# A change to a kernel

A Trainium2 kernel in raw Bass. Each change is traced through the code before it is run; then its result is given, and at the end why.

## The inputs

From the reference program:

~~~python
kernel_name = 'mk_xattn_ffn_d4_seqx_r8_df6a52'
~~~

The reference program's inputs, by name, type and shape:

~~~text
x: float32 [8, 56, 256]
ctx_2048: float32 [8, 1500, 256]
itok_BxS_0_1023: int32 [8, 56]
mask_BxS2_bk0: bool [8, 1500]
mask_BxS2_ff1: float32 [8, 1500]
L0_xattn_W_kvc: float32 [256, 64]
L0_xattn_W_dq: float32 [256, 96]
L0_xattn_W_uq: float32 [96, 2048]
L0_xattn_W_qr: float32 [96, 1024]
L0_xattn_W_uk: float32 [64, 2048]
L0_xattn_W_kr: float32 [64, 64]
L0_xattn_W_uv: float32 [64, 2048]
L0_xattn_W_o: float32 [2048, 256]
L0_ffn_W1: float32 [1024, 256]
L0_ffn_W2: float32 [256, 1024]
L1_ffn_gate_w: float32 [16, 256]
L1_ffn_expert_gate_up: float32 [16, 352, 256]
L1_ffn_expert_down: float32 [16, 256, 176]
L1_ffn_shared_gate_up: float32 [1408, 256]
L1_ffn_shared_down: float32 [256, 704]
L1_ffn_shared_gate_vec: float32 [1, 256]
L2_xattn_Wq: float32 [256, 256]
L2_xattn_bq: float32 [256]
L2_xattn_Wk: float32 [256, 256]
L2_xattn_bk: float32 [256]
L2_xattn_Wv: float32 [256, 256]
L2_xattn_bv: float32 [256]
L2_xattn_Wqf: float32 [64, 16]
L2_xattn_Wkf: float32 [64, 16]
L2_xattn_Wo: float32 [256, 256]
L2_xattn_bo: float32 [256]
L2_ffn_w_gate: float32 [704, 256]
L2_ffn_w_up: float32 [704, 256]
L2_ffn_w_down: float32 [256, 704]
L2_ffn_up_reorder_index: int32 [256]
L2_ffn_down_reorder_index: int32 [704]
L3_xattn_Wq: float32 [256, 2048]
L3_xattn_Wk: float32 [256, 2048]
L3_xattn_Wv: float32 [256, 2048]
L3_xattn_Wo: float32 [2048, 256]
L3_ffn_gate_w: float32 [256, 8]
L3_ffn_w_gate_up: float32 [8, 256, 1024]
L3_ffn_w_down: float32 [8, 512, 256]
L3_ffn_shared_gate_up: float32 [256, 1024]
L3_ffn_shared_down: float32 [512, 256]
~~~

## The kernel

This version passes the check below. Parts that the changes do not touch are left out, as marked.

~~~python
from contextlib import ExitStack
import numpy as np
import concourse.bass as bass
from concourse import mybir
F32 = mybir.dt.float32
BF16 = mybir.dt.bfloat16
I32 = mybir.dt.int32
U32 = mybir.dt.uint32
U8 = mybir.dt.uint8
ACT = mybir.ActivationFunctionType
ALU = mybir.AluOpType
AXIS = mybir.AxisListType
REDUCE = bass.bass_isa.ReduceOp
P = 128
B, S, D = 8, 56, 256
SP = 64
# ... lines 17 to 20 left out
LK = 1500
# ... lines 22 to 26 left out
DMA = 16
class InOrder:
    def __init__(self, eng, sem, n=0):
        self.eng, self.sem, self.n, self.base = eng, sem, n, 0
    def __call__(self, ins):
        ins.then_inc(self.sem, 1)
        self.n += 1
        self.eng.wait_ge(self.sem, self.base + self.n)
    def loop(self, i, first, per_turn):
        self.base, self.n = first + i * per_turn, 0
# ... lines 37 to 42 stand in the diff
        def sb(name, shape, dt=F32):
            return ctx.enter_context(nc.sbuf_tensor(name, shape, dt))
        self.x_rows = sb("x_rows", [P, PAIRS, D])
        self.xn_rows = sb("xn_rows", [P, PAIRS, D])
        self.xn_cols = sb("xn_cols", [P, DC, T])
        self.ident = sb("ident", [P, P])
        self.idle = sb("idle", [P, 512], BF16)
        self.bn = sb("bn", [P, PAIRS, 6])
        self.mean_var = sb("mean_var", [P, PAIRS, 2])
        self.var_eps = sb("var_eps", [P, PAIRS])
        self.rstd = sb("rstd", [P, PAIRS])
        self.minus_half = sb("minus_half", [P, PAIRS])
        self.psum = ctx.enter_context(nc.psum_tensor("psum", [P, 8, 512], F32))
        self.stage_sems = []
        self.const_ready = self.sem("const_ready")
        self.dve_step = self.sem("dve_step")
        self.act_step = self.sem("act_step")
        self.pool_step = self.sem("pool_step")
        self.ln_stats = self.sem("ln_stats")
        self.ln_rstd = self.sem("ln_rstd")
        self.ln_rows = self.sem("ln_rows")
        self.ln_turned = self.sem("ln_turned")
        self.ln_cols = self.sem("ln_cols")
        self.fp8_order_in = self.sem("fp8_order_in")
        self.fp8_down_in = self.sem("fp8_down_in")
        self.fp8_rows_in = self.sem("fp8_rows_in")
        self.fp8_exponents = self.sem("fp8_exponents")
        self.fp8_rounded = self.sem("fp8_rounded")
        self.keep_sems()
        self.norms = 0
        self.turn_of = {}
        self.dve_n = self.act_n = self.pool_n = 0
    def sem(self, name):
        self.stage_sems.append(self.nc.alloc_semaphore(name=name))
        return self.stage_sems[-1]
    def keep_sems(self):
        self.stage_sems = []
    def retire_sems(self):
        self.nc.clear_and_free_semaphores(self.stage_sems)
        self.nc.all_engine_barrier()
        self.stage_sems = []
    def open_memory_inputs(self, ctx):
        def sb(name, shape):
            return ctx.enter_context(self.nc.sbuf_tensor("c_" + name, shape, F32))
        self.ctx_t = sb("ctx_t", [P, 2, DC, LK])
        self.w_all = sb("w_all", [P, 3, FG])
# ... lines 89 to 92 left out
        def parts(name, shape):
            return tuple(ctx.enter_context(self.nc.sbuf_tensor(f"c_{name}_{k}", shape, F32R)) for k in ("hi", "lo"))
# ... lines 95 to 104 left out
    def first_context_hi(self, act):
        act.sem_inc(self.t_hi_ready, AHEAD)
# ... lines 107 to 112 left out
    def first_context_lo(self, dve):
        dve.sem_inc(self.t_lo_ready, AHEAD)
# ... lines 115 to 122 left out
        dram = self.dram
# ... lines 124 to 131 left out
    def open_kv_sums(self, ctx):
        self.kv_sums = ctx.enter_context(self.nc.sbuf_tensor("kv_sums", [P, B, 8, 34], F32))
# ... lines 134 to 147 left out
    def ln_vector(self, dve, link, k):
# ... lines 149 to 154 left out
        dve.tensor_scalar(self.var_eps[:, :], self.mean_var[:, :, 1], EPS, None,
                          ALU.add).then_inc(self.ln_stats, 1)
# ... lines 157 to 160 left out
    def ln_pool(self, pool, k):
        pool.wait_ge(self.ln_stats, k + 1)
        pool.tensor_tensor(self.rstd[:, :], self.var_eps[:, :], self.minus_half[:, :],
                           ALU.pow).then_inc(self.ln_rstd, 1)
    def keep_busy(self, pe, n, bank=5):
# ... lines 166 to 180 left out
def hinted_loop(eng, first, end):
    return eng.bass.Fori(first, end, 1, engines=(eng.engine,), hint_back_edge=True)
def unpad(cols):
    return cols.rearrange("p (b s) -> p b s", b=B)[:, :, 0:S]
def packed(cols):
    return cols.rearrange("p (b s) -> p b s", b=B)
# ... lines 187 to 194 stand in the diff
        def _(act):
            write(act, 0)
# ... lines 197 to 200 left out
H, HD = 16, 128
KVC, QC, R = 64, 96, 64
WIN = 9
GQ = 14
GROUPS = S // GQ
GR = GQ * WIN
HH = H // 2
ROW0 = GQ * HH
def window_attention(core):
    nc, dram, ps = core.nc, core.dram, core.psum
    k_ln = core.new_norm()
    dve0, Z = core.dve_n, AHEAD
    scale = 1.0 / float(np.sqrt(np.float32(HD + R)))
    ctx = ExitStack()
    with ctx:
        def sb(name, shape, dt=F32):
            return ctx.enter_context(nc.sbuf_tensor(name, shape, dt))
# ... lines 218 to 235 left out
        seg_k = sb("seg_k", [GR, B * GROUPS], I32)
        seg_r = sb("seg_r", [ROW0, B * GROUPS], I32)
        win_k = sb("win_k", [GR, 1])
        seq_row = sb("seq_row", [GR, B * GROUPS])
        win_r = sb("win_r", [ROW0, WIN])
        diag = sb("diag", [ROW0, GR])
# ... lines 242 to 260 left out
        sem = core.sem
# ... lines 262 to 264 left out
        idx_in = sem("w_idx_in")
# ... lines 266 to 292 left out
        lat_mm = sem("w_lat_mm")
# ... lines 294 to 300 stand in the diff
                eng.dma_start(core.x_rows[k * SP:k * SP + S, b // 2, :], dram["x"][b]).then_inc(x_loaded, DMA)
        @block.sync
        def _(sp):
            sp.dma_start(core.ident[:, :], dram["c_ident"]).then_inc(core.const_ready, DMA)
            load_rows(sp, 1)
            sp.dma_start(w_kvc_t[:, :], dram["w_kvc_t"]).then_inc(fold_in, DMA)
            sp.dma_start(w_kr2[:, :], dram["w_kr2"]).then_inc(fold_in, DMA)
            sp.dma_start(w_dq[:, :, :], dram["w_dq"]).then_inc(down_in, DMA)
            sp.dma_start(w_key[:, :, 0:KVC], dram["w_kvc"]).then_inc(fold_in, DMA)
            for dst, src in ((w_qr, "w_qr"), (rope_q, "c_rope_q")):
                sp.dma_start(dst[:, :, :], dram[src]).then_inc(query_in, DMA)
            for dst, src in ((seg_k, "seg_k"), (win_k, "c_win_k"), (seq_row, "c_seq_row"),
                             (seg_r, "seg_r"), (win_r, "c_win_r"), (diag, "c_diag")):
                sp.dma_start(dst[:, :], dram[src]).then_inc(idx_in, DMA)
            for dst, src in ((w_uv_t, "w_uv_t"), (w_o, "w_o")):
                sp.dma_start(dst[:, :, :], dram[src]).then_inc(out_in, DMA)
        @block.gpsimd
        def _(pool):
            pool.wait_ge(halves, 1)
            core.ln_pool(pool, k_ln)
            pool.sem_inc(q_staged, Z)
# ... lines 322 to 341 left out
        def _(pe):
            for x in (got_turned, key_mm, val_mm, score_mm, prob_turned, lat_mm):
                pe.sem_inc(x, Z)
# ... lines 345 to 444 left out
            def output(i):
# ... lines 446 to 449 left out
                if i % 2:
                    ins.then_inc(out_mm, 1)
# ... lines 452 to 477 left out
        def _(act):
            load_rows(act, 0)
            for dst, src in ((w_uq_t, "w_uq_t"), (w_uk_t, "w_uk_t")):
                act.dma_start(dst[:, :, :], dram[src]).then_inc(absorb_in, DMA)
            for x in (got_t_ready, key_latent, val_ready, exped, prob_t_ready):
                act.sem_inc(x, Z)
# ... lines 484 to 553 left out
        def _(dve):
            link = InOrder(dve, core.dve_step, dve0)
            for x in (key_ready, score_sb, maxed, normed, lat_ready):
                dve.sem_inc(x, Z)
# ... lines 558 to 563 left out
            dve.wait_ge(idx_in, DMA * 6)
            link(dve.tensor_scalar(row_f[:, :], seg_k[:, :], win_k[:, 0:1], 0.0, ALU.add, ALU.max))
            link(dve.tensor_scalar(row_c[:, :], row_f[:, :], float(LK - 1), None, ALU.min))
            dve.tensor_tensor(rows_at[:, :], row_c[:, :], seq_row[:, :], ALU.add).then_inc(rows_known, 1)
# ... lines 568 to 609 left out
            def scored(b):
# ... lines 611 to 615 left out
                dve.scalar_tensor_tensor(scores[:, b % 2, :, :], ps[0:ROW0, 5:7, 0:gt], scale,
                                         mask[:, b * GROUPS:(b + 1) * GROUPS, :].rearrange("p g r -> p (g r)")
                                         .unsqueeze(1).to_broadcast([ROW0, 2, gt]),
                                         ALU.mult, ALU.add).then_inc(score_sb, 1)
# ... lines 620 to 629 left out
            def mixed(b):
                dve.wait_ge(lat_mm, Z + b + 1)
                dst = lat[:, :, b * SP:b * SP + S].rearrange("p j (g q) -> p g j q", g=GROUPS)
                dve.tensor_copy(dst, ps[:, 7, 0:GROUPS * ROW0].rearrange("p (g j q) -> p g j q", g=GROUPS, q=GQ)) \
# ... lines 634 to 646 left out
            for a in range(2):
                dve.wait_ge(out_mm, a + 1)
                link(dve.tensor_tensor(core.x_rows[:, 2 * a:2 * a + 2, :].rearrange("p i d -> p (i d)"),
                                       core.x_rows[:, 2 * a:2 * a + 2, :].rearrange("p i d -> p (i d)"),
# ... lines 651 to 656 stand in the diff
QMIN, QMAX = -32768.0, 32767.0
ROUND = 1.5 * 2.0 ** 23
def lookup_ffn(core):
    nc, dram, ps = core.nc, core.dram, core.psum
    k_ln = core.new_norm()
    dve0 = core.dve_n
    ctx = ExitStack()
    with ctx:
        def sb(name, shape, dt=F32):
            return ctx.enter_context(nc.sbuf_tensor(name, shape, dt))
        w1 = sb("f_w1", [P, DC, FF0])
        w2 = sb("f_w2", [P, FT0, D])
        tenths = sb("f_tenths", [P, 2, TOK])
        act_t = sb("f_act_t", [P, FT0, T])
# ... lines 671 to 679 stand in the diff
        @block.gpsimd
        def _(pool):
            core.ln_pool(pool, k_ln)
        @block.tensor
        def _(pe):
            core.ln_tensor(pe, k_ln)
            pe.wait_ge(core.ln_cols, core.cols_ready(k_ln))
            pe.wait_ge(w_in, 2 * DMA)
            for f in range(FT0):
# ... lines 689 to 692 left out
                                    start=(c == 0), stop=(c == DC - 1))
                ins.then_inc(up_mm, 1)
            pe.wait_ge(acted, FT0)
            for i in range(PAIRS):
                for f in range(FT0):
                    ins = pe.matmul(ps[:, 6 + i // 2, (i % 2) * D:(i % 2 + 1) * D],
                                    act_t[:, f, i * P:(i + 1) * P], w2[:, f, :],
                                    start=(f == 0), stop=(f == FT0 - 1))
                if i % 2:
                    ins.then_inc(out_mm, 1)
        @block.scalar
# ... lines 704 to 711 left out
        def _(dve):
            link = InOrder(dve, core.dve_step, dve0)
            core.ln_vector(dve, link, k_ln)
            link(dve.memset(act_t[:, :, :], 0.0))
            for f in range(FT0):
                dve.wait_ge(up_mm, f + 1)
# ... lines 718 to 721 left out
                link(dve.tensor_scalar(t, t, QMAX, ROUND, ALU.min, ALU.add))
                dve.tensor_scalar(t, t, ROUND, None, ALU.subtract).then_inc(rounded, 1)
            core.first_context_lo(dve)
            for a in range(2):
                dve.wait_ge(out_mm, a + 1)
                rows = core.x_rows[:, 2 * a:2 * a + 2, :].rearrange("p i d -> p (i d)")
# ... lines 728 to 733 stand in the diff
QUAD = 32
# ... lines 735 to 744 left out
def memory_attention_and_features(core):
    nc, dram, ps = core.nc, core.dram, core.psum
    k_ln = core.new_norm()
    dve0, pool0, Z = core.dve_n, core.pool_n, AHEAD
    fp8 = core.fp8_weights
    ctx = ExitStack()
    with ctx:
        def sb(name, shape, dt=F32):
            return ctx.enter_context(nc.sbuf_tensor("c_" + name, shape, dt))
# ... lines 754 to 778 left out
        sem = core.sem
        t_in = core.memory_t_in
        names = ("r_in", "mask_in", "scored", "q_staged",
                 "score_mm", "maxed", "mask_read", "exped", "turned", "turned_sb", "out_mm", "added",
                 "kt_mm", "k_hi_ready", "k_lo_ready", "v_mm", "v_sb",
                 "feat_mm", "feat_act", "key_summed", "sum_mm", "sum_sb", "sum_turned", "sum_kept")
        (r_in, mask_in, scored, q_staged,
         score_mm, maxed, mask_read, exped, turned, turned_sb, out_mm, added,
         kt_mm, k_hi_ready, k_lo_ready, v_mm, v_sb,
         feat_mm, feat_act, key_summed, sum_mm, sum_sb, sum_turned, sum_kept) = (
            sem("c_" + n) for n in names)
        t_hi_ready, t_lo_ready, w_lo_ready = core.t_hi_ready, core.t_lo_ready, core.memory_w_lo
        weights = core.memory_w_splits()
# ... lines 792 to 800 stand in the diff
            for k in range(2):
                sp.dma_start(ctx_r[:, k, :, :], dram["ctx_r"][k]).then_inc(r_in, DMA)
            fp8.load(sp)
            with sp.Fori(1, PAIRS) as n:
# ... lines 805 to 813 left out
                sp.wait_ge(out_mm, Z + n)
# ... lines 815 to 817 left out
        def _(pool):
            core.ln_pool(pool, k_ln)
            pool.sem_inc(q_staged, Z)
# ... lines 821 to 831 left out
        def _(pe):
            for s in (score_mm, turned, out_mm, kt_mm, v_mm, feat_mm, sum_mm, sum_turned):
                pe.sem_inc(s, Z)
# ... lines 835 to 861 left out
            def mix(n):
# ... lines 863 to 868 left out
                ins.then_inc(out_mm, 1)
# ... lines 870 to 939 left out
            def turn_sums(b):
# ... lines 941 to 944 left out
                ins.then_inc(sum_turned, 1)
# ... lines 946 to 969 left out
        def _(act):
            for s in (exped, turned_sb, k_hi_ready, feat_act, sum_sb):
                act.sem_inc(s, Z)
# ... lines 973 to 1002 left out
            def keep_sums(b):
                act.wait_ge(sum_mm, Z + (ROUNDS + 1) * (b + 1))
                act.wait_ge(sum_turned, Z + b)
# ... lines 1006 to 1019 left out
        def _(dve):
            link = InOrder(dve, core.dve_step, dve0)
            for s in (maxed, mask_read, added, k_lo_ready, v_sb, key_summed, sum_kept):
                dve.sem_inc(s, Z)
# ... lines 1024 to 1029 left out
            def mask_scores(n):
# ... lines 1031 to 1038 left out
                dve.scalar_tensor_tensor(prob[:, :].rearrange("p (m n) -> p m n", m=3), ps[:, 0:3, 0:KN],
                                         1.0 / 16.0, mask_add.rearrange("p (m n) -> p m n", m=3),
                                         ALU.mult, ALU.add).then_inc(scored, 1)
# ... lines 1042 to 1044 left out
            def add_out(n):
# ... lines 1046 to 1048 left out
                dve.wait_ge(out_mm, Z + n + 1)
                row = core.x_rows[:, n, :]
                dve.scalar_tensor_tensor(row, ps[:, 2, 0:D], inv[:, 0:1], row,
                                         ALU.mult, ALU.add).then_inc(added, 1)
# ... lines 1053 to 1070 left out
            def keep_kv(b):
                dve.wait_ge(sum_turned, Z + b + 1)
                kv = ps[:, 3, 0:2 * P].rearrange("p (h w) -> p h w", w=QUAD)
                k = ps[:, 3, 2 * P:4 * P].rearrange("p (h w) -> p h w", w=QUAD)
                dst = kv_sums[:, b, :, :]
# ... lines 1076 to 1079 left out
                dve.tensor_copy(dst[hi, :, 2 * HD2 + 1], k[hi, :, 0]).then_inc(sum_kept, 1)
            def sequence(b, each_tile=None):
# ... lines 1082 to 1084 left out
                for e in range(6):
                    dve.wait_ge(k_hi_ready, Z + 6 * b + e + 1)
                    at = slice((e % 3) * KN, (e % 3 + 1) * KN)
                    dve.scalar_tensor_tensor(k_lo[:, e // 3, at], ps[:, 4 + e % 3, 0:KN],
                                             b_k[:, e // 3:e // 3 + 1], k_hi[:, e // 3, at].bitcast(F32),
                                             ALU.add, ALU.subtract).then_inc(k_lo_ready, 1)
# ... lines 1091 to 1094 left out
                for u in range(ROUNDS):
# ... lines 1096 to 1107 left out
                    for x in range(2):
# ... lines 1109 to 1114 left out
                        else:
                            dve.wait_ge(key_summed, Z + KT * b + t + x)
                            dve.scalar_tensor_tensor(feat_sum[:, :, :], feat[:, u % 2, x, :, :],
                                                     mask_now[:, t + x:t + x + 1], feat_sum[:, :, :],
                                                     ALU.mult, ALU.add).then_inc(key_summed, 1)
                        if each_tile:
                            each_tile(t + x)
            for b in range(B):
# ... lines 1123 to 1128 left out
                    add_out(n)
                elif n + 1 < PAIRS:
# ... lines 1131 to 1136 stand in the diff
    dve0 = core.dve_n
    ctx = ExitStack()
    with ctx:
        def sb(name, shape, dt=F32):
            return ctx.enter_context(nc.sbuf_tensor("l_" + name, shape, dt))
        w_q = sb("w_q", [P, DC, D])
        w_o = sb("w_o", [P, DC, D])
        w_qf = sb("w_qf", [P, FG])
        b_q = sb("b_q", [P, 2])
        b_v = sb("b_v", [P, D])
        b_o = sb("b_o", [P, D])
        q_t = sb("q_t", [P, 2, T])
        feat_t = sb("feat_t", [P, HP, T])
        den = sb("den", [P, PAIRS, NH2])
        vals = sb("vals", [P, PAIRS, D])
        bias = sb("bias", [P, PAIRS, D])
        vals_t = sb("vals_t", [P, DC, T])
        sem = core.sem
        w_in, q_mm, q_sb, feat_mm, feat_sb, att_mm, divided, turned, turned_sb, out_mm = (sem("l_" + n) for n in (
# ... lines 1156 to 1164 stand in the diff
            sp.dma_start(b_o[:, :], dram["l_b_o"].partition_broadcast(P)).then_inc(w_in, DMA)
        n_in = DMA * (len(loads) + 2)
        @block.gpsimd
        def _(pool):
            core.ln_pool(pool, k_ln)
        @block.tensor
        def _(pe):
            core.keep_busy(pe, 11)
            core.ln_tensor(pe, k_ln)
            pe.wait_ge(core.ln_cols, core.cols_ready(k_ln))
            pe.wait_ge(w_in, n_in)
            for g in range(2):
# ... lines 1177 to 1199 left out
                                       core.ident[:, :])
            ins.then_inc(turned, 1)
            pe.wait_ge(turned_sb, DC)
            for i in range(PAIRS):
                for c in range(DC):
                    ins = pe.matmul(ps[:, 6 + i // 2, (i % 2) * D:(i % 2 + 1) * D],
                                    vals_t[:, c, i * P:(i + 1) * P], w_o[:, c, :],
                                    start=(c == 0), stop=(c == DC - 1))
                if i % 2:
                    ins.then_inc(out_mm, 1)
            core.keep_busy(pe, 8)
        @block.scalar
        def _(act):
            core.ln_scalar(act, k_ln)
            act.wait_ge(w_in, n_in)
            for g in range(2):
                act.wait_ge(q_mm, g + 1)
                act.activation(q_t[:, g, :], ps[:, 2 + g, :], ACT.Identity, bias=b_q[:, g:g + 1]) \
# ... lines 1218 to 1222 left out
            for c in range(DC):
                act.copy(vals_t[:, c, :], ps[:, 4 + c, :]).then_inc(turned_sb, 1)
        @block.vector
        def _(dve):
            link = InOrder(dve, core.dve_step, dve0)
            core.ln_vector(dve, link, k_ln)
            dve.wait_ge(w_in, n_in)
            for i in range(PAIRS):
# ... lines 1231 to 1238 left out
                link(dve.tensor_tensor(vals[:, i, :].rearrange("p (h e) -> p h e", h=HP),
                                       bias[:, i, :].rearrange("p (h e) -> p h e", h=HP),
                                       got[:, :, 0:2 * HD2], ALU.add))
                link(dve.tensor_scalar(den[:, i, :], den[:, i, :], 1e-8, None, ALU.add))
# ... lines 1243 to 1245 left out
            for i in range(PAIRS):
                link(dve.tensor_tensor(core.x_rows[:, i, :], core.x_rows[:, i, :], b_o[:, :], ALU.add))
            for a in range(2):
                dve.wait_ge(out_mm, a + 1)
                rows = core.x_rows[:, 2 * a:2 * a + 2, :].rearrange("p i d -> p (i d)")
# ... lines 1251 to 1256 stand in the diff
GLOBAL_DIV = 448.0 * 6.0
# ... lines 1258 to 1261 left out
def fp8_scales(eng, link, peak, scale, inv):
    link(eng.tensor_scalar(scale, peak, 1.0 / FP8_MAX, 1e-30, ALU.mult, ALU.max))
    link(eng.reciprocal(inv, scale))
class Fp8Weights:
    def __init__(self, core, ctx):
        def sb(name, shape, dt=F32):
            return ctx.enter_context(core.nc.sbuf_tensor("q_" + name, shape, dt))
        self.core = core
        self.order = sb("order", [P, FT2], I32)
        self.rows = sb("w_rows", [P, 2, FT2, D])
        self.down = sb("wd_rows", [P, DC, FF2])
        self.peak = sb("peak", [P, FP8_TILES])
        self.scale = sb("w_scale", [P, FP8_TILES])
        self.inv = sb("w_inv", [P, FP8_TILES])
        self.rows_hi = sb("w_rows_hi", [P, 2, FT2, D], F32R)
        self.down_hi = sb("wd_rows_hi", [P, DC, FF2], F32R)
    def load(self, sp):
        core = self.core
# ... lines 1280 to 1282 left out
        core = self.core
        pool.wait_ge(core.fp8_order_in, DMA)
        for k, src in enumerate(("q_w_gate", "q_w_up")):
# ... lines 1286 to 1304 left out
        core = self.core
# ... lines 1306 to 1314 left out
def quantised_ffn(core):
    nc, dram, ps = core.nc, core.dram, core.psum
    k_ln = core.new_norm(turned=False)
    dve0, pool0 = core.dve_n, core.pool_n
    ctx = ExitStack()
    with ctx:
        def sb(name, shape, dt=F32):
            return ctx.enter_context(nc.sbuf_tensor("q_" + name, shape, dt))
        fp8 = core.fp8_weights
        w_parts = (fp8.rows_hi[:, :, :, :].bitcast(F32), fp8.rows[:, :, :, :])
# ... lines 1325 to 1344 left out
        sem = core.sem
        (w_turned, w_cols_ready, peak_known, peak_all, x_quant, x_turned,
         x_cols_ready, up_mm, silued, hid_ready, peak2_known, peak2_all, hid_quant, hid_turned, hid_cols_ready,
         out_mm, row_scales) = (sem("q_" + n) for n in (
# ... lines 1349 to 1355 stand in the diff
            core.ln_pool(pool, k_ln)
# ... lines 1357 to 1361 left out
        def _(pe):
# ... lines 1363 to 1374 left out
            for f in range(FT2):
                w = min(P, FF2 - f * P)
                pe.wait_ge(w_cols_ready, n - 5)
                for m, part in enumerate(wd_parts):
                    for c in range(DC):
                        ins = pe.transpose(ps[0:w, 2 + n % 6, m * D + c * P:m * D + (c + 1) * P],
                                           part[:, c, f * P:f * P + w], core.ident[:, :])
                ins.then_inc(w_turned, 1)
                n += 1
            core.keep_busy(pe, 24, bank=0)
            for i in range(PAIRS):
                pe.wait_ge(x_quant, i + 1)
                for c in range(DC):
# ... lines 1388 to 1391 left out
            for i in range(PAIRS):
# ... lines 1393 to 1402 left out
                ins.then_inc(up_mm, 1)
            pe.wait_ge(hid_ready, PAIRS)
            core.keep_busy(pe, 22)
            for i in range(PAIRS):
# ... lines 1407 to 1421 left out
                if i % 2:
                    ins.then_inc(out_mm, 1)
            core.keep_busy(pe, 8)
        @block.scalar
        def _(act):
# ... lines 1427 to 1444 left out
            for i in range(PAIRS):
                act.wait_ge(up_mm, i + 1)
                if i >= 2:
                    act.wait_ge(hid_ready, i - 1)
                act.activation(silu[:, i % 2, :].rearrange("p (a n) -> p a n", a=2),
                               ps[:, 4 * (i % 2):4 * (i % 2) + 2, 0:half], ACT.Silu,
                               scale=x_scale[:, i:i + 1]).then_inc(silued, 1)
# ... lines 1452 to 1460 left out
        def _(dve):
# ... lines 1462 to 1490 left out
            for i in range(PAIRS):
                dve.wait_ge(silued, i + 1)
# ... lines 1493 to 1501 left out
            for i in range(PAIRS):
# ... lines 1503 to 1505 left out
                link(dve.tensor_tensor(hid[:, i, :], hid[:, i, :], unit[:, :], ALU.add))
# ... lines 1507 to 1509 left out
            for i in range(PAIRS):
                dve.wait_ge(out_mm, i // 2 + 1)
                row = core.x_rows[:, i, :]
                ins = dve.scalar_tensor_tensor(row, ps[:, 6 + i // 2, (i % 2) * D:(i % 2 + 1) * D],
                                               hid_scale[:, i:i + 1], row, ALU.mult, ALU.add)
                if i % 2:
# ... lines 1516 to 1521 stand in the diff
    nc, dram, ps = core.nc, core.dram, core.psum
    k_ln = core.new_norm()
    dve0, Z = core.dve_n, AHEAD
    ctx = ExitStack()
    with ctx:
        def sb(name, shape, dt=F32):
            return ctx.enter_context(nc.sbuf_tensor("a_" + name, shape, dt))
# ... lines 1529 to 1531 left out
        q_all = sb("q_all", [P, DC, B, H * S])
# ... lines 1533 to 1555 left out
        sem = core.sem
        w_in = [sem(f"a_w_in{s}") for s in range(WS)]
        names = ("raw_in", "t_hi_ready", "t_lo_ready", "r_hi_ready", "r_lo_ready", "head_mm",
# ... lines 1559 to 1561 left out
                 "out_mm", "half_mm",
                 "cleared")
        (raw_in, t_hi_ready, t_lo_ready, r_hi_ready, r_lo_ready, head_mm,
# ... lines 1565 to 1567 left out
         out_mm, half_mm,
         cleared) = (
            sem("a_" + n) for n in names)
        turns = H // WS
        scale = 1.0 / float(np.sqrt(HD))
        raw_t = raw[:, 0:DC * LK].rearrange("p (c k) -> p c k", c=DC)
        raw_r = raw[0:KP, :].rearrange("p (t d) -> p t d", t=KT)
# ... lines 1575 to 1583 stand in the diff
                sp.wait_ge(r_hi_ready, Z + 3 * b)
                sp.wait_ge(r_lo_ready, Z + 3 * b)
# ... lines 1586 to 1602 left out
            sp.wait_ge(w_lo_ready, Z + H)
            for s in range(WS):
                weights(H + s, s)
            with sp.Fori(1, turns) as i:
                for s in range(WS):
                    sp.wait_ge(w_lo_ready, Z + H + (i - 1) * WS + s + 1)
                    weights((turns + i) * WS + s, s)
        @block.gpsimd
        def _(pool):
            core.ln_pool(pool, k_ln)
            pool.sem_inc(q_staged, Z)
            def stage(i, x):
# ... lines 1615 to 1619 left out
            pool.wait_ge(fold_sb, Z + H)
# ... lines 1621 to 1626 left out
        def _(pe):
            for x in (head_mm, fold_mm, score_mm, turned, mix_mm, mix_turned, v_mm, out_mm):
                pe.sem_inc(x, Z)
# ... lines 1630 to 1719 left out
            for x in range(2):
                if x == 1:
                    pe.wait_ge(fold_sb, Z + H)
# ... lines 1723 to 1732 left out
            def value(n, s):
                pe.wait_ge(w_lo_ready, Z + H + n + 1)
# ... lines 1735 to 1741 left out
            def output(n, s):
                pe.wait_ge(v_lo_ready, Z + n + 1)
                pe.wait_ge(w_lo_ready, Z + H + n + 1)
# ... lines 1745 to 1751 left out
                ins.then_inc(out_mm, 1)
# ... lines 1753 to 1758 left out
        def _(act):
            for x in (w_hi_ready, head_hi_ready, v_hi_ready, exped, q_hi_ready, t_hi_ready, r_hi_ready, p_hi_ready,
                      mix_kept):
                act.sem_inc(x, Z)
# ... lines 1763 to 1770 left out
            def split_weights(n, i, s):
                act.wait_ge(w_in[s], DMA * (i + 1))
# ... lines 1773 to 1845 left out
            def split_outputs(n):
                s = n % WS
                act.wait_ge(w_in[s], DMA * (turns + n // WS + 1))
                act.wait_ge(out_mm, Z + n - WS + 1)
# ... lines 1850 to 1856 left out
            for n in range(H):
                act.wait_ge(v_mm, Z + n + 1)
                act.wait_ge(out_mm, Z + n - 1)
# ... lines 1860 to 1863 left out
        def _(dve):
            link = InOrder(dve, core.dve_step, dve0)
            for x in (x_lo_ready, w_lo_ready, head_lo_ready, v_lo_ready, fold_sb, maxed, q_lo_ready, t_lo_ready,
                      r_lo_ready, p_lo_ready, mix_sb):
                dve.sem_inc(x, Z)
# ... lines 1869 to 1968 left out
            def split_outputs(n):
                s = n % WS
                dve.wait_ge(w_hi_ready, Z + H + n + 1)
# ... lines 1972 to 1980 left out
            for n in range(H):
# ... lines 1982 to 1985 left out
                if n + 2 < H:
                    split_outputs(n + 2)
            for a, done in enumerate((half_mm, out_mm)):
                dve.wait_ge(done, (Z if a else 0) + H)
                rows = core.x_rows[:, 2 * a:2 * a + 2, :].rearrange("p i d -> p (i d)")
# ... lines 1991 to 1996 stand in the diff
def moe(core, tag, experts, top_k, tiles, shared_gate, per_owner, more_stages):
    nc, dram, ps = core.nc, core.dram, core.psum
    k_ln = core.new_norm()
    dve0 = core.dve_n
    ne = experts + 1
    nl = experts + int(shared_gate)
    ctx = ExitStack()
    with ctx:
        def sb(name, shape, dt=F32):
            return ctx.enter_context(nc.sbuf_tensor(tag + name, shape, dt))
        w_gate = sb("gate", [P, DC, nl])
        w = sb("w", [P, SLOTS, PACK])
        before = sb("before", [P, experts, experts])
# ... lines 2010 to 2024 left out
        eq = sb("eq", [P, PAIRS, experts * experts])
        rank = sb("rank", [P, PAIRS, experts])
        total = sb("total", [P, PAIRS])
        combine = sb("combine", [P, PAIRS, ne])
        sem = core.sem
        gate_in = sem(tag + "gate_in")
        w_in = [sem(f"{tag}w_in{s}") for s in range(SLOTS)]
        (gate_mm, maxed, exped, combined, comb_turned, comb_hi_ready, comb_lo_ready, x_hi_ready, x_lo_ready,
         w_hi_ready, w_lo_ready, up_mm, silued, product, scaled, hid_hi_ready, hid_lo_ready, owner_mm,
         down_mm, half_mm, cleared) = (sem(tag + n) for n in (
            "gate_mm", "maxed", "exped", "combined", "comb_turned", "comb_hi_ready", "comb_lo_ready",
            "x_hi_ready", "x_lo_ready", "w_hi_ready", "w_lo_ready", "up_mm", "silued", "product", "scaled",
            "hid_hi_ready", "hid_lo_ready", "owner_mm", "down_mm", "half_mm", "cleared"))
        def tok(x, c):
            return unpad(x[:, c, :])
        def split(x, y):
# ... lines 2041 to 2049 stand in the diff
                sp.dma_start(w[:, s, :], dram[tag + "pack"][s]).then_inc(w_in[s], DMA)
            with sp.Fori(1, turns) as i:
                for s in range(SLOTS):
                    sp.wait_ge(w_hi_ready, (i - 1) * SLOTS + s + 1)
                    sp.wait_ge(w_lo_ready, (i - 1) * SLOTS + s + 1)
                    sp.dma_start(w[:, s, :], dram[tag + "pack"][i * SLOTS + s]).then_inc(w_in[s], DMA)
        @block.gpsimd
        def _(pool):
            core.ln_pool(pool, k_ln)
        @block.tensor
        def _(pe):
            core.ln_tensor(pe, k_ln)
            pe.wait_ge(core.ln_cols, core.cols_ready(k_ln))
            pe.wait_ge(gate_in, 2 * DMA)
# ... lines 2064 to 2068 left out
            def up(n, s, first=False):
                pe.wait_ge(w_lo_ready, n + 1)
                if not first:
                    pe.wait_ge(silued, n - 1)
                    pe.wait_ge(product, n - 1)
# ... lines 2074 to 2079 left out
                ins.then_inc(up_mm, 1)
# ... lines 2081 to 2085 left out
            def down(n, s, first=False, last=False):
# ... lines 2087 to 2095 left out
                ins.then_inc(down_mm, 1)
# ... lines 2097 to 2122 left out
        def _(act):
# ... lines 2124 to 2127 left out
            def split_weights(n, i, s):
                act.wait_ge(w_in[s], DMA * (i + 1))
                if not (isinstance(n, int) and n < SLOTS):
                    act.wait_ge(down_mm, n - SLOTS + 1)
# ... lines 2132 to 2139 left out
            def silu(n, s, first=False):
                act.wait_ge(up_mm, n + 1)
                if not first:
                    act.wait_ge(product, n - 1)
                act.activation(gate_silu[:, s % 2, :], ps[:, 2 + s % 2, 0:TOK], ACT.Silu).then_inc(silued, 1)
            def hidden(n, s, first=False):
                act.wait_ge(scaled, n + 1)
                if not first:
                    act.wait_ge(down_mm, n - 1)
# ... lines 2149 to 2172 left out
        def _(dve):
# ... lines 2174 to 2181 left out
            def product_of(n, s):
                dve.wait_ge(silued, n + 1)
                dve.tensor_tensor(prod[:, s % 2, :], gate_silu[:, s % 2, :], ps[:, 4 + s % 2, 0:TOK],
                                  ALU.mult).then_inc(product, 1)
# ... lines 2186 to 2227 left out
            def gated(n, i, s, more=True, early=False):
                if not early:
                    product_of(n, s)
                dve.wait_ge(product, n + 1)
# ... lines 2232 to 2244 left out
            for n in range(tiles - SLOTS, tiles):
                gated(n, n // SLOTS, n % SLOTS, more=(n + 2 < tiles))
            for a, done, count in ((0, half_mm, 1), (1, down_mm, tiles)):
                dve.wait_ge(done, count)
                rows = core.x_rows[:, 2 * a:2 * a + 2, :].rearrange("p i d -> p (i d)")
                link(dve.tensor_tensor(rows, rows, ps[:, a, :], ALU.add))
# ... lines 2251 to 2256 stand in the diff
TILES3 = (E3 + 1) * I3 // P
def moe_1(core):
    moe(core, "m1_", E1, K1, TILES1, shared_gate=True, per_owner=1, more_stages=True)
def moe_3(core):
    moe(core, "m3_", E3, K3, TILES3, shared_gate=False, per_owner=SLOTS, more_stages=False)
# ... lines 2262 to 2270 left out
def layouts(a):
    out = {"x": a["x"], "c_ident": np.eye(P, dtype=np.float32)}
    seg = a["itok_BxS_0_1023"].reshape(B, GROUPS, GQ)
    out["seg_k"] = np.repeat(seg.transpose(2, 0, 1).reshape(GQ, B * GROUPS), WIN, axis=0)
    out["seg_r"] = np.tile(seg.transpose(2, 0, 1).reshape(GQ, B * GROUPS), (HH, 1))
    win = np.arange(WIN, dtype=np.float32) - (WIN - 1)
    out["c_win_k"] = np.tile(win, GQ)[:, None]
    out["c_seq_row"] = np.tile(np.repeat(np.arange(B, dtype=np.float32) * LK, GROUPS), (GR, 1))
    out["c_win_r"] = np.tile(win, (ROW0, 1))
# ... lines 2280 to 2282 left out
    ctx = a["ctx_2048"]
# ... lines 2284 to 2356 left out
def program(nc, dram):
    with ExitStack() as ctx:
        core = Core(nc, ctx, dram)
        with ExitStack() as early, ExitStack() as memory:
            for stage in STAGES_A:
                if stage is lookup_ffn:
                    core.open_kv_sums(early)
                    core.open_fp8_weights(early)
                    core.open_memory_inputs(memory)
                stage(core)
                if stage is memory_attention_and_features:
                    memory.close()
                if stage is moe_1:
                    core.retire_sems()
        for stage in STAGES_B:
            stage(core)
        store(core)
STAGES_A = [window_attention, lookup_ffn, memory_attention_and_features, moe_1, linear_attention, quantised_ffn]
STAGES_B = [full_attention, moe_3]
def kernel(**inputs):
# ... lines 2377 to 2381 left out
    arrays, dram = {}, {}
    for name, a in layouts({k: _np.asarray(v) for k, v in inputs.items()}).items():
        arrays[f"in_{name}"] = a
        dram[name] = nc.dram_tensor(f"in_{name}", a.shape, _mybir.dt.from_np(a.dtype),
                                    kind="ExternalInput").ap()
    dram["out"] = nc.dram_tensor("out_0", (B, S, D), _mybir.dt.float32, kind="ExternalOutput").ap()
    program(nc, dram)
    r = _run(nc, [arrays], core_ids=[0])
    return r.results[0]["out_0"]
~~~

## The check

Each version is built for the chip and then run in the instruction-level simulator with its race detector on. The run must end, and the outputs must be finite and agree with the reference within bounds. A version can fail by a data race, a semaphore race, a deadlock, NaN or inf, wrong values, a read of memory that it has not written, or a refusal by the build. The simulator fills memory that was never written with NaN and refuses most reads of bytes that still belong to an earlier tile.

## Change 1, to the kernel above

~~~diff
--- before.py
+++ after.py
@@ -37,6 +37,19 @@
     def end(self, first, per_turn, turns):
         assert self.n == per_turn, (self.n, per_turn)
         self.base, self.n = 0, first + per_turn * turns
+class Stage:
+    def __init__(self, nc):
+        self.nc = nc
+    def sync(self, program):
+        program(self.nc.sync)
+    def gpsimd(self, program):
+        program(self.nc.gpsimd)
+    def tensor(self, program):
+        program(self.nc.tensor)
+    def scalar(self, program):
+        program(self.nc.scalar)
+    def vector(self, program):
+        program(self.nc.vector)
 class Core:
     def __init__(self, nc, ctx, dram):
         self.nc, self.dram = nc, dram
@@ -187,8 +200,10 @@
 def store(core):
     dram = core.dram
     stored = core.sem("stored")
-    with core.nc.Block(no_gpsimd_drain=True) as block:
+    if True:
+        block = Stage(core.nc)
         def write(eng, k):
+            eng.wait_ge(core.dve_step, core.dve_n)
             for b in range(k, B, 2):
                 eng.dma_start(dram["out"][b], core.x_rows[k * SP:k * SP + S, b // 2, :]).then_inc(stored, DMA)
         @block.scalar
@@ -294,7 +309,7 @@
         lat_ready = sem("w_lat_ready")
         out_mm = sem("w_out_mm")
         gt = GROUPS * GR
-        block = ctx.enter_context(nc.Block(no_gpsimd_drain=True))
+        block = Stage(nc)
         def load_rows(eng, k):
             eng.wait_ge(zeroed, 1)
             for b in range(k, B, 2):
@@ -651,6 +666,7 @@
                                        ps[:, 3 + a, :], ALU.add))
                 core.row_stats(dve, link, a)
             core.dve_n = link.n
+        core.freed = (out_mm, 2)
 FF0 = 1024
 FT0 = FF0 // P
 STEP = 0.1
@@ -671,9 +687,10 @@
         sem = core.sem
         w_in, up_mm, rounded, acted, out_mm = (sem("f_" + n) for n in
                                                ("weights_in", "up_mm", "rounded", "acted", "out_mm"))
-        block = ctx.enter_context(nc.Block(no_gpsimd_drain=True))
+        block = Stage(nc)
         @block.sync
         def _(sp):
+            sp.wait_ge(*core.freed)
             sp.dma_start(w1[:, :, :], dram["f_w1"]).then_inc(w_in, DMA)
             sp.dma_start(w2[:, :, :], dram["f_w2"]).then_inc(w_in, DMA)
             core.load_memory_inputs(sp)
@@ -728,6 +745,7 @@
                 link(dve.tensor_tensor(rows, rows, ps[:, 6 + a, :], ALU.add))
                 core.row_stats(dve, link, a)
             core.dve_n = link.n
+        core.freed = (out_mm, 2)
 NH2, HD2, FD2 = 16, 16, 64
 HP = NH2 // 2
 VW = 2 * HD2
@@ -792,9 +810,10 @@
         kv_sums = core.kv_sums
         def bank_of(u, i):
             return FBANKS[(4 * u + i) % len(FBANKS)]
-        block = ctx.enter_context(nc.Block(no_gpsimd_drain=True))
+        block = Stage(nc)
         @block.sync
         def _(sp):
+            sp.wait_ge(*core.freed)
             for k in range(2):
                 sp.dma_start(mask_u8[k * SP:(k + 1) * SP, :],
                              dram["c_mask"][k].partition_broadcast(SP)).then_inc(mask_in, DMA)
@@ -1131,6 +1150,7 @@
                     mask_scores(n + 1)
             keep_kv(B - 1)
             core.dve_n = link.n
+        core.freed = (sum_turned, Z + B)
 def linear_attention(core):
     nc, dram, ps = core.nc, core.dram, core.psum
     k_ln = core.new_norm()
@@ -1156,9 +1176,10 @@
             "weights_in", "q_mm", "q_sb", "feat_mm", "feat_sb", "att_mm", "divided", "turned", "turned_sb",
             "out_mm"))
         loads = ((w_q[:, :, :], "l_w_q"), (w_o[:, :, :], "l_w_o"), (w_qf[:, :], "l_w_qf"), (b_q[:, :], "l_b_q"))
-        block = ctx.enter_context(nc.Block(no_gpsimd_drain=True))
+        block = Stage(nc)
         @block.sync
         def _(sp):
+            sp.wait_ge(*core.freed)
             for dst, src in loads:
                 sp.dma_start(dst, dram[src]).then_inc(w_in, DMA)
             sp.dma_start(b_v[:, :], dram["l_b_v"].partition_broadcast(P)).then_inc(w_in, DMA)
@@ -1251,6 +1272,7 @@
                 link(dve.tensor_tensor(rows, rows, ps[:, 6 + a, :], ALU.add))
                 core.row_stats(dve, link, a)
             core.dve_n = link.n
+        core.freed = (out_mm, 2)
 FF2 = 704
 FT2 = -(-FF2 // P)
 FP8_MAX = 448.0
@@ -1349,7 +1371,7 @@
             "w_turned", "w_cols_ready", "peak_known", "peak_all",
             "x_quant", "x_turned", "x_cols_ready", "up_mm", "silued", "hid_ready", "peak2_known", "peak2_all",
             "hid_quant", "hid_turned", "hid_cols_ready", "out_mm", "row_scales"))
-        block = ctx.enter_context(nc.Block(no_gpsimd_drain=True))
+        block = Stage(nc)
         half = FF2 // 2
         @block.gpsimd
         def _(pool):
@@ -1516,6 +1538,7 @@
                     link(ins)
                     core.row_stats(dve, link, i // 2)
             core.dve_n = link.n
+        core.freed = (out_mm, 2)
 RT = H * S // P
 WS = 4
 def full_attention(core):
@@ -1575,9 +1598,10 @@
         def query_tile(i, x):
             return q_all[:, :, bass.ds(2 * i + x // RT, 1), x % RT * P:(x % RT + 1) * P] \
                 .rearrange("p c b n -> p c (b n)")
-        block = ctx.enter_context(nc.Block(no_gpsimd_drain=True))
+        block = Stage(nc)
         @block.sync
         def _(sp):
+            sp.wait_ge(*core.freed)
             def weights(n, s):
                 sp.dma_start(w[:, s, :], dram["a_w"][n]).then_inc(w_in[s], DMA)
             def context_turned(b):
@@ -1991,6 +2015,7 @@
                 link(dve.tensor_tensor(rows, rows, ps[:, a, :], ALU.add))
                 core.row_stats(dve, link, a)
             core.dve_n = link.n
+        core.freed = (out_mm, Z + H)
 PACK = 4 * P + D + P
 SLOTS = 4
 LO_ROW = 32
@@ -2041,9 +2066,10 @@
             (x_h, x_l), (y_h, y_l) = x, y
             return (x_h, y_h), (x_h, y_l), (x_l, y_h)
         turns = tiles // SLOTS
-        block = ctx.enter_context(nc.Block(no_gpsimd_drain=True))
+        block = Stage(nc)
         @block.sync
         def _(sp):
+            sp.wait_ge(*core.freed)
             sp.dma_start(w_gate[:, :, :], dram[tag + "gate"]).then_inc(gate_in, DMA)
             sp.dma_start(before[:, :, :], dram[tag + "before"]).then_inc(gate_in, DMA)
             for s in range(SLOTS):
@@ -2251,6 +2277,7 @@
                 if more_stages:
                     core.row_stats(dve, link, a)
             core.dve_n = link.n
+        core.freed = (down_mm, tiles)
 E1, K1, I1, SI1 = 16, 4, 176, 704
 TILES1 = -(-(E1 * I1 + SI1) // P)
 E3, K3, I3 = 8, 2, 512
~~~

### Trace

1. The hunks in order.
 - Class `Stage`: `block.sync`, `block.tensor` and the rest run the function directly on the engine's stream.
 - `store`: Block replaced; `eng.wait_ge(core.dve_step, core.dve_n)` added before the output DMAs of `x_rows`.
 - `window_attention`: Block replaced; `core.freed = (out_mm, 2)`.
 - `lookup_ffn`: Block replaced; SP waits `*core.freed` before loading `f_w1`; `freed = (out_mm, 2)`.
 - `memory_attention_and_features`: the same SP wait before the mask DMAs; `freed = (sum_turned, Z + B)`.
 - `linear_attention`: the same SP wait before `l_w_q` and the others; `freed = (out_mm, 2)`.
 - `quantised_ffn`: Block replaced, no SP wait; `freed = (out_mm, 2)`.
 - `full_attention`: SP wait; `freed = (out_mm, Z + H)`.
 - `moe`: SP wait before the `gate`, `before` and pack DMAs; `freed = (down_mm, tiles)`.

2. `Stage`. The decorator calls `program(self.nc.sync)` at once, so each engine's instructions follow its own earlier ones. What goes is the join of all engines at the end of every stage. The Trainium skill states that the engines have their own instruction streams and meet only through semaphores. Whatever relied on that join now needs a semaphore chain: buffers reused across stages, PSUM banks, and the clearing of semaphores.

3. `store`. Does the final DMA see the last adds? The last `link(dve.tensor_tensor(rows, rows, ps[:, a, :], ALU.add))` increments `dve_step`, and `core.dve_n = link.n` records that count. The wait on both issuing queues covers every linked instruction. `dve_step` belongs to the set made before `self.keep_sems()`, so it is not retired. This place is ordered.

4. `lookup_ffn` start. `f_w1` may lie over the window stage's SBUF. SP waits for window `out_mm` = 2, incremented at the odd `i` of four. PE's last outputs have then read their operands, and those operands came from `lat` and the values behind it. DVE's later `x_rows` add reads `core.x_rows` and banks 3 and 4, not freed SBUF. `dve.memset(act_t...)` follows DVE's own `wait_ge(out_mm, 2)` in program order. The printed lines show no conflict there.

5. `memory_attention_and_features` start. SP waits for `f_out_mm` = 2. PE's second increment follows all reads of `act_t` and `w2`, so the lookup buffers are free. DVE still reads banks 6 and 7 for the residual add, but the LN chain makes later PE work on those rows wait for DVE statistics. The lines of `ln_tensor` are left out, so its banks are not settled here.

6. `moe_1` start. SP waits for `sum_turned` = Z + 8, reached by PE's last `turn_sums`. DVE's `keep_kv(B - 1)` after that reads PSUM bank 3 and writes `kv_sums`, which lives in `early`. The last `add_out` placement is partly left out. Nothing printed fails there.

7. `retire_sems`, which the diff leaves alone. `program` does, after `moe_1`: `core.retire_sems()`, that is `self.nc.clear_and_free_semaphores(self.stage_sems)` and only then `self.nc.all_engine_barrier()`. Which semaphores are in the list? `sem()` appends every one to `stage_sems`, and `keep_sems()` emptied it once in `Core`. So the list holds all `w_`, `f_`, `c_` and `m1_` semaphores, `moe_1`'s own `gate_in`, `w_in`, `w_hi_ready`, `up_mm` and `down_mm` included.

8. What orders the clear after the last waits of `moe_1`? Before, leaving the Block joined the engines, and the clear came after it. Now the engine that issues the clear comes to it when its own stream gets there. The printed lines do not show which engine that is. Take Pool as an example: its `moe_1` program is only `core.ln_pool(pool, k_ln)`, so it comes there after the LN statistics, with none of the 28 tiles done (E1·I1 + SI1 = 16·176 + 704 = 3520; 3520/128 rounds up to 28). SP stops issuing after its last pack wait on `w_hi_ready`/`w_lo_ready`, well before the last `down`. ACT and PE's last `down` finish before DVE's `wait_ge(down_mm, 28)` is met. If DVE issued it, its last `down_mm` wait would come after the work of the others on these semaphores, but that is the one favourable case.

9. Values for the Pool case. Tile 0 needs PE's `pe.wait_ge(w_lo_ready, n + 1)` with 1, tile 14 needs 15 and tile 27 needs 28. A clear to 0 during the first tiles takes away increments already made, while DMAs with +16 on `w_in[s]` are in flight. Neither the clear nor those waits carries an ordering against the other. The barrier behind the clear cannot help, since it orders only what comes after it.

10. Could the clear call itself join the engines first? Its body is not printed. The explicit `all_engine_barrier()` behind it shows the kernel supplying joins outside the call, and none is supplied in front. This remains a doubt as to the kind of failure, which the next step narrows.

11. `linear_attention` after the clear. Its SP begins with `sp.wait_ge(*core.freed)`, with `core.freed = (down_mm, 28)` set by `moe_1`. That `down_mm` is `m1_down_mm`, in `stage_sems`, therefore cleared to 0 and freed before the wait, which follows the barrier. Who raises it to 28? Only `moe_1`'s `down`, which is past. If its number is handed to one of the new `l_` semaphores, those advance only after `pe.wait_ge(w_in, n_in)`, `act.wait_ge(w_in, n_in)` and `dve.wait_ge(w_in, n_in)`, and `w_in` is raised by DMAs behind the stuck SP wait. So even with a safe clear, the kernel stops here.

12. The remaining stages, briefly. `quantised_ffn` has no SP program; its weights were loaded in the memory stage. `full_attention` waits on `q_out_mm` = 2, allocated after the retirement, so that wait is sound. `moe_3` waits on `a_out_mm` = Z + H, matching the `Z` that PE adds plus H outputs; also sound.

13. Weighing. Two faults stand. The stuck wait in `linear_attention` is certain on every schedule that reaches it. The clear of `moe_1`'s live semaphores comes before it in every stream: with no join ahead of it, it is unordered with waits and increments of other engines, and a race detector should report that first. If the clear call joins the engines by itself, the result is a deadlock instead. The forecast is a semaphore race at the retirement after `moe_1`, with a hang as the second possibility.

Verdict before the run: it fails with a semaphore race (chance of passing: 3 in 100).

### Result

The version failed with a data race.

~~~text
PsumBankConflict: PSUM bank conflict (core 0): PE WRITE(psum) and the earlier DVE READ(psum) both use PSUM bank 6, partitions 0-31, and nothing orders them: the earlier instruction is DVE instruction #175 and engine PE is only synchronized with DVE instructions through #174.
Prior Instruction I-1528 : DVE TensorTensor wait:S[f_out_mm]>=1 out=[dt.float32@x_rows_set:[[1024, 128], [1, 512]]] in=[dt.float32@x_rows_set:[[1024, 128], [1, 512]], dt.float32@psum_set+3072:[[4096, 128], [1, 512]]] op=AluOpType.add  update:S[dve_step]++1
Current Instruction I-1837 :  PE Matmult out=[dt.float32@psum_set+3072:[[4096, 128], [1, 500]]] in=[dt.float32r@c_t_hi_set+1000:[[3000, 128], [1, 500]], dt.float32r@c_wk_hi_set:[[512, 128], [1, 128]]] start_tensor_calc=True stop_tensor_calc=False tile_size=(128, 128) tile_position=(0, 0) 
~~~

## Trying a fix

The message sets PE matmul I-1837, writing bank 6 from `c_t_hi`, against DVE I-1528, instruction #175: lookup's residual add for a=0, which waits for `f_out_mm` >= 1 and reads `ps[:, 6 + a, :]`. PE is synchronized with DVE only through #174. `block = Stage(nc)` in `lookup_ffn` removed the join, and only SP received a wait in the memory stage. PE's first context matmuls read no normalised rows and are issued ahead of the LN chain's wait on PE, so the LN chain does not hold them. Every engine needs DVE's last use ordered before its next stage. `dve_step` at `core.dve_n` supplies that and also covers quantised `hid_scale`, read after `out_mm`; the memory stage ends in an unlinked copy, so it needs `sum_kept`. Trace steps 7 to 9 and 11 hold too: a join must precede the clear, and linear attention must not wait on retired `down_mm`.

~~~diff
--- before.py
+++ after.py
@@ -91,5 +91,10 @@
     def keep_sems(self):
         self.stage_sems = []
+    def free_after(self, sem, n):
+        self.freed = (sem, n)
+        for eng in (self.nc.gpsimd, self.nc.tensor, self.nc.scalar, self.nc.vector):
+            eng.wait_ge(sem, n)
     def retire_sems(self):
+        self.nc.all_engine_barrier()
         self.nc.clear_and_free_semaphores(self.stage_sems)
         self.nc.all_engine_barrier()
@@ -667,5 +672,5 @@
                 core.row_stats(dve, link, a)
             core.dve_n = link.n
-        core.freed = (out_mm, 2)
+        core.free_after(core.dve_step, core.dve_n)
 FF0 = 1024
 FT0 = FF0 // P
@@ -746,5 +751,5 @@
                 core.row_stats(dve, link, a)
             core.dve_n = link.n
-        core.freed = (out_mm, 2)
+        core.free_after(core.dve_step, core.dve_n)
 NH2, HD2, FD2 = 16, 16, 64
 HP = NH2 // 2
@@ -1151,5 +1156,5 @@
             keep_kv(B - 1)
             core.dve_n = link.n
-        core.freed = (sum_turned, Z + B)
+        core.free_after(sum_kept, Z + B)
 def linear_attention(core):
     nc, dram, ps = core.nc, core.dram, core.psum
@@ -1273,5 +1278,5 @@
                 core.row_stats(dve, link, a)
             core.dve_n = link.n
-        core.freed = (out_mm, 2)
+        core.free_after(core.dve_step, core.dve_n)
 FF2 = 704
 FT2 = -(-FF2 // P)
@@ -1539,5 +1544,5 @@
                     core.row_stats(dve, link, i // 2)
             core.dve_n = link.n
-        core.freed = (out_mm, 2)
+        core.free_after(core.dve_step, core.dve_n)
 RT = H * S // P
 WS = 4
@@ -2016,5 +2021,5 @@
                 core.row_stats(dve, link, a)
             core.dve_n = link.n
-        core.freed = (out_mm, Z + H)
+        core.free_after(core.dve_step, core.dve_n)
 PACK = 4 * P + D + P
 SLOTS = 4
@@ -2278,5 +2283,5 @@
                     core.row_stats(dve, link, a)
             core.dve_n = link.n
-        core.freed = (down_mm, tiles)
+        core.free_after(core.dve_step, core.dve_n)
 E1, K1, I1, SI1 = 16, 4, 176, 704
 TILES1 = -(-(E1 * I1 + SI1) // P)
~~~

PE now waits until both lookup adds and their linked statistics are done, so bank 6 is free. The DVE counts rise in one ordered chain and survive retirement, and the barrier precedes the clear. The waits go one way, without a full join at each stage. Remaining risks are Pool or ACT work in left-out lines that DVE's last instruction does not cover, and a `sum_kept` count other than Z + B. Both seem less likely than a pass. Chance of passing: 74 in 100.

The patched version passed the check.

The run confirms that the patched version passes; it was not run on a chip. No run tested the barrier before the clear, `sum_kept` or the later handovers alone. "Every engine needs DVE's last use ordered" is too wide: only work on reused bytes or banks does. That the statistics are linked is a guess at left-out lines. That "a join must precede the clear" is not shown either: the body of `clear_and_free_semaphores`, which might join the engines itself, is not printed. The patch cures the race but over-orders: Pool, PE and ACT now start each next stage only after DVE's last counted work of the one before, which brings back much of the removed join. Of PE's context matmuls, only those into a bank that a lookup add still reads had to wait for that add.

## Why change 1 failed

The Trainium skill's PSUM page decides the case: accesses by two engines to one bank and quadrant must be ordered. Before the change, the exit from `nc.Block` likely joined the engines between these two stages. A run on the chip would go wrong if the two overlap: `PSUM_COLLISION` with wrong data. A write finishing before the read would also replace the sum.

The trace in hindsight. Step 5 went wrong: "the LN chain makes later PE work on those rows wait for DVE statistics". That covers only matmuls that PE issues behind its wait for the normalised rows. Setting `ps[:, 6 + a, :]` beside `ps[:, 4 + e % 3, 0:KN]` shows bank 6 in both stages, with no printed wait of PE on the add. The step left the matter at the banks of `ln_tensor`.

Step 12 called the wait of `full_attention` on `q_out_mm` sound. It is satisfiable, but it does not cover DVE's reads of `hid_scale` after that count; whether new loads take those bytes is not printed. The step also did not set the weight transposes of `quantised_ffn` into `ps[0:w, 2 + n % 6, ...]`, which reach banks 6 and 7 and take no normalised rows, beside DVE's adds from `ps[:, 6 + a, :]` in `linear_attention`. Whether a wait in the left-out lines orders the two cannot be told.

Step 13 ranked the clear first, although `moe_1` comes after the memory stage.

The faults of steps 7 to 11 did not show in the failing run. The patched version has neither in the form traced: `all_engine_barrier()` now stands before the clear as well, and `linear_attention` waits on `dve_step`, which is not retired, instead of `m1_down_mm`.

To carry over. When a join between stages is removed, list, for each PSUM bank and quadrant, each engine's last access in one stage and every other engine's first access in the next, reads as well as writes, and name the wait or chain of waits that orders them. Do the same for SBUF bytes that are reused, where at least one of the two accesses writes, and there pair each engine's last access with its own first access in the next stage as well. A dependency through normalised rows does not hold back a matmul that takes other operands and is issued ahead of the wait for those rows.
